# A change to a kernel

A Trainium2 kernel in raw Bass. Each change is traced through the code before it is run; then its result is given, and at the end why.

## The inputs

From the reference program:

~~~python
kernel_name = 'mk_vit_tower_postln_d2_tok_img256_r4_8ef08d'
~~~

The reference program's inputs, by name, type and shape:

~~~text
x: float32 [64, 1, 84, 84]
L0_tok_W: float32 [7, 64]
L0_tok_b: float32 [64]
L0_attn_Q: float32 [64, 64]
L0_attn_K: float32 [64, 64]
L0_attn_V: float32 [64, 64]
L0_ffn_Wr: float32 [64, 8]
L0_ffn_br: float32 [8]
L0_ffn_W1: float32 [8, 64, 64]
L0_ffn_b1: float32 [8, 64]
L0_ffn_g1: float32 [8, 64]
L0_ffn_be1: float32 [8, 64]
L0_ffn_m1: float32 [8, 64]
L0_ffn_v1: float32 [8, 64]
L0_ffn_W2: float32 [8, 64, 64]
L0_ffn_b2: float32 [8, 64]
L0_ffn_g2: float32 [8, 64]
L0_ffn_be2: float32 [8, 64]
L0_ffn_m2: float32 [8, 64]
L0_ffn_v2: float32 [8, 64]
L0_ffn_Wo: float32 [8, 64, 64]
L0_ffn_bo: float32 [8, 64]
L1_attn_E: float32 [64, 256]
L1_attn_Dx: float32 [256, 64]
L1_attn_Dy: float32 [256, 64]
L1_ffn_W_gat: float32 [64, 16]
L1_ffn_att_src: float32 [4, 4]
L1_ffn_att_dst: float32 [4, 4]
L1_ffn_b_gat: float32 [16]
L1_ffn_ln_gamma: float32 [16]
L1_ffn_ln_beta: float32 [16]
L1_ffn_W1: float32 [4, 64, 128]
L1_ffn_b1: float32 [4, 128]
L1_ffn_W2: float32 [4, 128, 64]
L1_ffn_b2: float32 [4, 64]
L1_ffn_edge_index: int32 [2, 262144]
~~~

## The kernel

This version passes the check below. Parts that the changes do not touch are left out, as marked.

~~~python
from contextlib import ExitStack
import numpy as np
import concourse.bass as bass
from concourse import mybir
ALU = mybir.AluOpType
ACT = mybir.ActivationFunctionType
F32 = mybir.dt.float32
BF16 = mybir.dt.bfloat16
I32 = mybir.dt.int32
AX_X = mybir.AxisListType.X
B, IMG = 64, 84
T, D = 64, 64
NTOK = B * T
P = 128
NC = NTOK // P
TILE = 512
NT = NTOK // TILE
CPT = TILE // P
# ... lines 19 to 89 left out
    def __init__(self, eng, sem, base=0):
        self.eng, self.sem, self.base, self.n = eng, sem, base, 0
# ... lines 92 to 108 left out
    st = ExitStack()
    st.sb = lambda name, shape, dt=F32: st.enter_context(nc.sbuf_tensor(name, shape, dt))
    st.sem = lambda name: new_semaphore(nc, G, name)
    return st
def new_semaphore(nc, G, name):
    G.semaphores.append(nc.alloc_semaphore(name=name))
# ... lines 115 to 119 left out
    G.semaphores = []
# ... lines 121 to 123 left out
    def __init__(self, st, name, x, out, sq, xc=None):
# ... lines 125 to 167 left out
class ToFeatures:
# ... lines 169 to 173 left out
    def tensor(self, pe, G):
        for k in range(NT):
            if self.per:
                pe.wait_ge(self.ready, k * CPT // LC + 1)
            for i in range(CPT):
                ins = pe.transpose(G.bank[k][0:D, i * P:(i + 1) * P], self.src[:, k * CPT + i, :], G.ident[:, :])
            ins.then_inc(self.turned, 1)
    def scalar(self, act, G):
        for k in range(0, NT, 2):
            act.wait_ge(self.turned, k + 1)
            act.copy(self.dst[:, k * TILE:(k + 1) * TILE], G.bank[k][0:D, :]).then_inc(self.kept_act, 1)
    def vector(self, dve, G):
        for k in range(1, NT, 2):
            dve.wait_ge(self.turned, k + 1)
            dve.tensor_copy(self.dst[:, k * TILE:(k + 1) * TILE], G.bank[k][0:D, :]).then_inc(self.kept_dve, 1)
    def wait(self, eng):
        eng.wait_ge(self.kept_act, NT // 2)
        eng.wait_ge(self.kept_dve, NT // 2)
def tokens_and_counts(nc, G, A):
    with stage(nc, G) as st:
# ... lines 194 to 210 left out
        zero = st.sb("zero_weights", [P, P], BF16)
# ... lines 212 to 242 left out
        with nc.Block() as block:
            @block.sync
            def _(sp):
# ... lines 246 to 252 left out
                sp.dma_start(G.ident[:, :], A["c_ident"]).then_inc(c_in, 16)
            @block.scalar
            def _(act):
# ... lines 256 to 261 left out
                act.copy(srcf[:, :], e_i[:, 0, :]).then_inc(float_s, 1)
                act.copy(dstf[:, :], e_i[:, 1, :]).then_inc(float_s, 1)
                act.wait_ge(lo_ready, 1)
                act.copy(lo[:, :], e_i[:, 1, :]).then_inc(float_s, 1)
                act.wait_ge(key_ready, 1)
                act.activation(G.keys[:, CAND:CAND + EW], srcf[:, :], ACT.Copy, bias=-1.0).then_inc(float_s, 1)
                for k in range(4):
                    act.wait_ge(wj_mm, k + 1)
                    act.copy(Wj[:, 8 * k:8 * k + 8, :], G.bank[4 + k][0:IMG, :]).then_inc(wj_kept, 1)
                for k in range(4):
                    act.wait_ge(rows_mm, k + 1)
                    act.copy(Y[:, :, 16 * k:16 * k + 16, :].rearrange("w v b i -> w b v i"),
# ... lines 274 to 304 left out
            def _(pe):
# ... lines 306 to 327 left out
                def count(u):
                    for e in range(W):
                        ins = pe.matmul(G.bank[0][:, 0:64], hot[u][:, :, e], hot[u][:, 64:P, e], start=False,
                                        stop=True, skip_group_check=True)
# ... lines 332 to 335 left out
                pe.matmul(G.bank[0][:, 0:64], zero[:, :], zero[:, 0:64], start=True, stop=True)
# ... lines 337 to 352 left out
            def _(dve):
                o = Steps(dve, own)
                dve.memset(zero[:, :], 0.0).then_inc(zero_s, 1)
# ... lines 356 to 412 left out
                    ins.then_inc(split_s, 1)
                dve.wait_ge(far_mm, 1)
                o.then(dve.tensor_copy(G.n_far[:, :], G.bank[1][:, 0:NC]))
def batch_rounds(G, eng):
    return (eng.value_load(G.rounds[0:1, 0:1], min_val=1, max_val=EW // 16),
            eng.value_load(G.batches[0:1, 0:1], min_val=1, max_val=EW // SORTED))
def scatter_round(G, A, pool, j, scat):
    for t in range(16 * j, 16 * j + 16):
        pool.indirect_dma_start(A["slots"], bass.IndirectOffsetOnAxis(ap=G.slot_idx[:, t:t + 1], axis=0),
                                G.slot_key[:, t:t + 1], None, bounds_check=NSLOT - 1,
                                oob_is_err=False).then_inc(scat, 16)
def scatter_last_batch(G, A, pool, scat, rounds):
    m, n = batch_rounds(G, pool)
    for j in rounds:
        with pool.If(m - n * RB > j - RB):
            scatter_round(G, A, pool, j, scat)
def wait_for_scatter(G, pool, scat, rounds):
    m, n = batch_rounds(G, pool)
    for j in rounds:
        with pool.If(m - n * RB > j - RB):
            if j == rounds[-1]:
                pool.wait_ge(scat, 256 * len(rounds))
            else:
                with pool.If(m - n * RB < j + 2 - RB):
                    pool.wait_ge(scat, 256 * (j - rounds[0] + 1))
def attention0_and_sort(nc, G, A):
    with stage(nc, G) as st:
        Qw = st.sb("q_w", [D, D])
        Kw = st.sb("k_w", [D, D])
        IV = st.sb("ident_v", [D, 2 * D])
        GT = st.sb("g_t", [D, D])
        Z = st.sb("z", [D, NTOK])
        HV = st.sb("h_and_v", [P, NC, 2 * D])
        other = st.sb("other_image", [P, P])
        S = st.sb("scores", [P, NC, P])
        ET = st.sb("probs_t", [P, NC, P])
        nmax = st.sb("neg_max", [P, NC])
        rmax = st.sb("row_max", [P, NC])
        rsum = st.sb("row_sum", [P, NC])
        rinv = st.sb("row_inv", [P, NC])
        R = st.sb("attn_sum", [P, NC, D])
        par_in = st.sem("attn0_params_in")
        g_mm = st.sem("g_mm")
        g_kept = st.sem("g_kept")
        z_mm, z_act, hv_mm, hv_act = st.sem("z_mm"), st.sem("z_kept"), st.sem("hv_mm"), st.sem("hv_kept")
        s_mm, s_max, s_neg, s_exp = st.sem("scores_mm"), st.sem("scores_max"), st.sem("scores_neg"), st.sem("probs")
        t_mm, t_act = st.sem("probs_turned"), st.sem("probs_t_kept")
        o_mm = st.sem("attn_out_mm")
        own_a = st.sem("attn0_dve_steps")
        rinv_s = st.sem("row_inv_ready")
        ln = LayerNorm(st, "ln0", R, G.tm, S[:, 0:NC // 2, :].rearrange("p c (u d) -> p (c u) d", u=2))
        tf = ToFeatures(st, "ln0_turn", G.tm, G.hT, ln.normed, True)
        iota = st.sb("bins_iota", [P, P], BF16)
        later_f = st.sb("later_f32", [P, P])
        later = st.sb("later", [P, P], BF16)
        upto = st.sb("upto", [P, P], BF16)
        zero = st.sb("zero_bf", [P, P], BF16)
        ones = st.sb("ones_bf", [P, P], BF16)
        none = st.sb("empty_slots", [P, PART])
        sk = st.sb("sorted_keys", [P, SORTED])
        k_i = st.sb("key_i", [P, SORTED], I32)
        full_i = st.sb("bin_raw_i", [P, SORTED], I32)
        bin_i = st.sb("bin_i", [P, SORTED], I32)
        loc_i = st.sb("loc_i", [P, SORTED], I32)
        pad = st.sb("pad_f", [P, SORTED])
        pad_i = st.sb("pad_i", [P, SORTED], I32)
        bin_f = st.sb("bin_f", [P, SORTED])
        bin_b = st.sb("bin_bf16", [P, SORTED], BF16)
        cont = st.sb("same_bin_as_before", [P, SORTED])
        pos = st.sb("place_in_run", [P, SORTED])
        rank = st.sb("rank_f", [P, SORTED])
        rank_i = st.sb("rank_i", [P, SORTED], I32)
        hot = st.sb("bin_one_hot", [P, SORTED, P], BF16)
        prod = st.sb("rank_prod", [P, 16, P], F32)
        tmax = st.sb("bin_max", [P, 1])
        tmx = st.sb("bin_max_all", [P, 1])
        p_i = st.sb("parts_i", [P, 1], I32)
        iota_s, c_in, none_s, none_in = st.sem("iota_s"), st.sem("later_in"), st.sem("empty_ready"), st.sem("emptied")
        tri_s, own0, own, hot_s = (st.sem("triangles"), st.sem("sort_dve_setup"), st.sem("sort_dve_steps"),
                                   st.sem("bin_one_hots"))
# ... lines 493 to 499 stand in the diff
        with nc.Block() as block:
            @block.gpsimd
            def _(pool):
                pool.iota(iota[:, :], [[1, P]], base=0, channel_multiplier=0,
                          allow_small_or_imprecise_dtypes=True).then_inc(iota_s, 1)
                pool.wait_ge(none_in, 16)
                m, n = batch_rounds(G, pool)
                with pool.Fori(0, n) as b:
                    pool.wait_ge(idx_s, b + 1)
                    pool.sem_inc(seen, 1)
                    with pool.If(n - b > 1):
                        for j in range(RB):
                            scatter_round(G, A, pool, j, scat)
                        pool.wait_ge(scat, b * (16 * SORTED) + 16 * SORTED)
                        pool.sem_inc(free, 1)
                pool.wait_ge(cnt_s, 1)
                pool.partition_all_reduce(tmx[:, :], tmax[:, :], P, bass.bass_isa.ReduceOp.max).then_inc(cmax_s, 1)
                scatter_last_batch(G, A, pool, scat_last, range(0, EARLY))
                wait_for_scatter(G, pool, scat_last, range(0, EARLY))
            @block.sync
            def _(sp):
                sp.dma_start(Qw[:, :], A["L0_attn_Q"]).then_inc(par_in, 16)
                sp.dma_start(Kw[:, :], A["L0_attn_K"]).then_inc(par_in, 16)
                sp.dma_start(IV[:, 0:D], A["c_ident"][0:D, 0:D]).then_inc(par_in, 16)
                sp.dma_start(IV[:, D:2 * D], A["L0_attn_VT"]).then_inc(par_in, 16)
                sp.dma_start(other[:, :], A["c_other"]).then_inc(par_in, 16)
                sp.dma_start(later_f[:, :], A["c_later"]).then_inc(c_in, 16)
                sp.wait_ge(none_s, 1)
                sp.dma_start(A["slots"].rearrange("(p s) o -> p (s o)", p=P)[:, 0:PART], none[:, :]).then_inc(none_in, 16)
                sp.wait_ge(none_in, 16)
            @block.tensor
            def _(pe):
                pe.wait_ge(par_in, 80)
                pe.matmul(G.bank[0][0:D, 0:D], Qw[:, :], Kw[:, :], start=True, stop=True).then_inc(g_mm, 1)
                pe.wait_ge(g_kept, 1)
                for k in range(NT):
                    pe.matmul(G.bank[k][0:D, :], GT[:, :], G.hT[:, k * TILE:(k + 1) * TILE],
                              start=True, stop=True).then_inc(z_mm, 1)
                for k in range(NT):
                    pe.wait_ge(z_act, k + 1)
                    for i in range(CPT):
                        c = slice((k * CPT + i) * P, (k * CPT + i + 1) * P)
                        ins = pe.matmul(G.bank[k][:, i * P:(i + 1) * P], Z[:, c], G.hT[:, c], start=True, stop=True)
                    ins.then_inc(s_mm, 1)
                for k in range(NT):
                    pe.wait_ge(s_max, (k + 1) * CPT)
                    for i in range(CPT):
                        c = k * CPT + i
# ... lines 548 to 567 stand in the diff
                    return pe.matmul(count, weights, x, start=start, stop=True, skip_group_check=True)
                add(zero[:, :], zero[:, :], start=True)
                m, n = batch_rounds(G, pe)
                with pe.Fori(0, n) as b:
                    def count_round(j):
                        pe.wait_ge(hot_s, b * RB + (j + 1))
                        for t in range(16 * j, 16 * j + 16):
                            add(later[:, :], hot[:, t, :])
                    for j in range(ALWAYS):
                        count_round(j)
                    for js in ASKED:
                        with pe.If(m - b * RB > js[0]):
                            for j in js:
                                count_round(j)
                    add(zero[:, :], zero[:, :]).then_inc(rank_mm, 1)
                    def total_rounds(js):
                        for t in range(16 * js[0], 16 * js[-1] + 16):
                            pe.matmul(total, ones[:, :], hot[:, t, :], start=False, stop=True, skip_group_check=True)
                    total_rounds(range(ALWAYS))
# ... lines 587 to 598 stand in the diff
                act.wait_ge(g_mm, 1)
                act.copy(GT[:, :], G.bank[0][0:D, 0:D]).then_inc(g_kept, 1)
                for k in range(NT):
                    act.wait_ge(z_mm, k + 1)
                    act.copy(Z[:, k * TILE:(k + 1) * TILE], G.bank[k][0:D, :]).then_inc(z_act, 1)
                for k in range(NT):
                    act.wait_ge(hv_mm, k + 1)
                    act.copy(HV[:, k * CPT:(k + 1) * CPT, :], G.bank[k][:, :]).then_inc(hv_act, 1)
                for k in range(NT):
                    act.wait_ge(s_neg, k + 1)
                    for c in range(k * CPT, (k + 1) * CPT):
                        act.activation(S[:, c, :], S[:, c, :], ACT.Exp, bias=nmax[:, c:c + 1],
# ... lines 611 to 617 stand in the diff
            def _(dve):
                dve.memset(none[:, :], -1.0).then_inc(none_s, 1)
                dve.memset(ones[:, :], 1.0)
                dve.memset(zero[:, :], 0.0).then_inc(tri_s, 1)
                f0 = Steps(dve, own0)
                dve.wait_ge(c_in, 16)
                dve.tensor_copy(later[:, :], later_f[:, :])
                dve.tensor_scalar(upto[:, :], later_f[:, :], -1.0, 1.0, ALU.mult, ALU.add).then_inc(tri_s, 1)
                f0.mark(dve.memset(cont[:, 0:1], 0.0))
                f0.wait()
                dve.wait_ge(iota_s, 1)
                m, n = batch_rounds(G, dve)
                wide = dve.value_load(G.wide[0:1, 0:1], min_val=0, max_val=1)
                def rounds_of(o, b, work):
                    for j in range(ALWAYS):
                        work(j)
                    o.wait()
                    dve.sem_inc(seen_dve, 1)
                    for js in ASKED:
                        at, j = o.n, js[0]
                        with dve.If(m - b * RB > j):
                            for i in js:
                                work(i)
                            o.wait()
                            dve.sem_inc(seen_dve, 1)
                        with dve.If(m - b * RB < j + 1):
                            dve.wait_ge(o.sem, o.base + at)
                            dve.sem_inc(o.sem, o.n - at)
                def sort_batch(o, b):
                    def sort_round(keys):
                        def work(j):
                            for h in range(2):
                                top = sk[:, 16 * j + 8 * h:16 * j + 8 * h + 8]
                                o.then(dve.max(top, keys))
                                dve.sem_inc(seen_dve, 1)
                                o.then(dve.match_replace(keys, top, keys, -1.0))
                                dve.sem_inc(seen_dve, 1)
                        return work
                    o.then(dve.memset(sk[:, :], -1.0))
                    dve.sem_inc(seen_dve, 1)
                    for is_wide, keys in ((0, cand), (1, both)):
                        at = o.n
                        with dve.If(wide > 0) if is_wide else dve.If(wide < 1):
                            rounds_of(o, b, sort_round(keys))
                        with dve.If(wide < 1) if is_wide else dve.If(wide > 0):
                            dve.wait_ge(o.sem, o.base + at)
                            dve.sem_inc(o.sem, o.n - at)
                    o.wait()
                sort_batch(f0, 0)
                oa = Steps(dve, own_a)
                dve.memset(G.ln_eps[:, :], LN_EPS)
                dve.wait_ge(par_in, 80)
                for k in range(NT):
                    dve.wait_ge(s_mm, k + 1)
                    for i in range(CPT):
                        c = k * CPT + i
                        ins = dve.tensor_tensor_reduce(out=S[:, c, :], in0=G.bank[k][:, i * P:(i + 1) * P],
                                                       in1=other[:, :], scale=1.0, scalar=-3e38, op0=ALU.add,
                                                       op1=ALU.max, accum_out=rmax[:, c:c + 1])
                        ins.then_inc(s_max, 1)
                    dve.wait_ge(s_max, (k + 1) * CPT)
                    dve.tensor_scalar(nmax[:, k * CPT:(k + 1) * CPT], rmax[:, k * CPT:(k + 1) * CPT], -1.0, None,
                                      ALU.mult).then_inc(s_neg, 1)
                with dve.Fori(0, n) as b:
                    o = Steps(dve, own, b * PER)
                    o.then(dve.memset(rank[:, :], 0.0))
                    o.mark(dve.tensor_scalar(pad[:, :], sk[:, :], 0.0, None, ALU.is_lt))
                    o.then(dve.tensor_copy(k_i[:, :], sk[:, :]))
                    o.then(dve.tensor_scalar(full_i[:, :], k_i[:, :], 17, None, ALU.arith_shift_right))
                    dve.wait_ge(sum_mm, b)
                    o.mark(dve.tensor_copy(bin_f[:, :], full_i[:, :]))
                    o.then(dve.tensor_copy(bin_b[:, :], full_i[:, :]))
                    dve.sem_inc(seen_dve, 1)
                    def one_hots(j):
                        c = slice(16 * j, 16 * j + 16)
                        o.then(dve.tensor_tensor(hot[:, c, :], iota[:, :].unsqueeze(1).to_broadcast([P, 16, P]),
                                                 bin_b[:, c].unsqueeze(2).to_broadcast([P, 16, P]), ALU.is_equal))
                        dve.sem_inc(hot_s, 1)
                    for j in range(ALWAYS):
                        one_hots(j)
                    dve.sem_inc(seen_dve, 1)
                    for js in ASKED:
                        here = o.n
                        with dve.If(m - b * RB > js[0]):
                            for j in js:
                                one_hots(j)
                            dve.sem_inc(seen_dve, 1)
# ... lines 705 to 725 left out
                    dve.sem_inc(seen_dve, 1)
# ... lines 727 to 735 left out
                    dve.sem_inc(read_s, 1)
# ... lines 737 to 741 left out
                    with dve.If(n - b > 1):
                        sort_batch(o, b + 1)
                        dve.sem_inc(seen_dve, 1)
# ... lines 745 to 749 left out
                dve.wait_ge(sum_mm, n)
                dve.tensor_tensor_reduce(out=prod[:, 0, :], in0=G.bank[7][:, 0:P], in1=G.ident[:, :], scale=1.0,
# ... lines 752 to 764 left out
                dve.wait_ge(s_exp, NC)
                oa.then(dve.reciprocal(rinv[:, :], rsum[:, :]))
                for k in range(4):
                    c = slice(8 * k, 8 * k + 8)
                    dve.wait_ge(o_mm, k + 1)
                    oa.then(dve.tensor_tensor(R[:, c, :], G.bank[k][:, :].rearrange("p (c d) -> p c d", d=D),
                                             rinv[:, c].unsqueeze(2).to_broadcast([P, 8, D]), ALU.mult))
                    oa.then(dve.tensor_tensor(R[:, c, :], R[:, c, :], HV[:, c, 0:D], ALU.add))
                ln.vector(dve)
                tf.vector(dve, G)
def experts0(nc, G, A):
    with stage(nc, G) as st:
# ... lines 777 to 806 left out
        l1_mm, l1_s, l2_mm, l2_s, gw_s, o_mm, o_s = (st.sem("e0_l1_mm"), st.sem("e0_l1_relu"), st.sem("e0_l2_mm"),
# ... lines 808 to 811 left out
        G.middle_written = st.sem("slots_written_1")
        NW = 6 + 2 * NPAIR
        with nc.Block() as block:
# ... lines 815 to 834 left out
            def _(pe):
# ... lines 836 to 841 left out
                pe.transpose(G.bank[6][0:EXP0, 0:P], gate[:, :], G.ident[:, :]).then_inc(gT_mm, 1)
# ... lines 843 to 860 left out
                def out(k):
# ... lines 862 to 864 left out
                    for i in range(CPT):
# ... lines 866 to 869 left out
                    ins.then_inc(o_mm, 1)
                N = NT * NPAIR
# ... lines 872 to 878 left out
                out(NT - 1)
                tf.tensor(pe, G)
            @block.scalar
            def _(act):
# ... lines 883 to 891 left out
                N = NT * NPAIR
# ... lines 893 to 909 left out
            def residual(dve, k):
                dve.wait_ge(o_mm, k + 1)
                c = slice(k * CPT, (k + 1) * CPT)
                dve.tensor_tensor(R[:, c, :], G.bank[4 + k % 2][:, 0:CPT * D].rearrange("p (c d) -> p c d", d=D),
                                  G.tm[:, c, :], ALU.add).then_inc(o_s, 1)
            @block.vector
            def _(dve):
# ... lines 917 to 940 left out
                for n in range(NT * NPAIR):
                    k, q = n // NPAIR, n % NPAIR
                    dve.wait_ge(l2_s, n + 1)
                    if q == 0 and k >= 2:
                        dve.wait_ge(o_mm, k - 1)
# ... lines 946 to 950 left out
                residual(dve, NT - 1)
                dve.wait_ge(o_s, NT)
# ... lines 953 to 957 left out
def sort_list(G, dve, o, rounds, seen=None):
# ... lines 959 to 971 left out
def attention1(nc, G, A):
    with stage(nc, G) as st:
# ... lines 974 to 979 left out
        CH = [NC, P]
# ... lines 981 to 986 left out
        total = st.sb("step_total", CH)
# ... lines 988 to 994 left out
        u_mm, u_s, sum_mm = st.sem("u_mm"), st.sem("u_relu"), st.sem("sum_mm")
# ... lines 996 to 1001 left out
        G.table_out = st.sem("table_out")
# ... lines 1003 to 1014 left out
        with nc.Block() as block:
# ... lines 1016 to 1038 left out
            def _(pe):
                pe.wait_ge(par_in, 64)
                pe.wait_ge(ones_s, 1)
                def sums(k):
                    pe.wait_ge(u_s, 2 * k + 2)
                    for c in range(k * CPT, (k + 1) * CPT):
# ... lines 1045 to 1049 left out
                for k in range(NT):
# ... lines 1051 to 1058 left out
                sums(NT - 1).then_inc(sum_mm, 1)
                pe.wait_ge(rate_s, 1)
                def spread(k):
                    for i in range(CPT):
                        c = k * CPT + i
                        ins = pe.matmul(G.bank[2 * (k % 2) + i // 2][:, (i % 2) * 2 * P:(i % 2 + 1) * 2 * P],
                                        G.ident[0:NC, c:c + 1].to_broadcast([NC, P]),
# ... lines 1066 to 1069 left out
                for k in range(NT):
# ... lines 1071 to 1073 left out
                    for i in range(CPT):
                        c = slice((k * CPT + i) * P, (k * CPT + i + 1) * P)
# ... lines 1076 to 1079 left out
                    if k + 2 < NT:
# ... lines 1081 to 1089 left out
                for k in range(NT):
# ... lines 1091 to 1119 left out
            def _(act):
                for n in range(2 * NT):
# ... lines 1122 to 1132 left out
            def _(dve):
# ... lines 1134 to 1150 left out
                dve.wait_ge(sum_mm, 1)
# ... lines 1152 to 1162 left out
                o.mark(dve.tensor_copy(by_image(total, 0, 1), by_image(u, 0, 1)))
                o.mark(dve.tensor_tensor(by_image(total, 1, T), by_image(grown, 0, T - 1), by_image(u, 1, T),
                                         ALU.add))
                o.wait()
                o.then(dve.tensor_scalar(total[:, :], total[:, :], L1_EPS, None, ALU.max))
                o.then(dve.reciprocal(rates[:, 0, :], total[:, :]))
# ... lines 1169 to 1171 left out
                def mask(k):
                    dve.wait_ge(st_mm, k + 1)
                    dve.tensor_tensor(SM[:, k * CPT:(k + 1) * CPT, :],
                                      G.bank[4 + k % 4][:, :].rearrange("p (c t) -> p c t", t=P),
                                      decay[:, :].unsqueeze(1).to_broadcast([P, CPT, P]), ALU.mult).then_inc(sm_s, 1)
                for k in range(NT):
# ... lines 1178 to 1194 left out
                mask(NT - 1)
# ... lines 1196 to 1202 left out
                for n in range(2 * NT):
# ... lines 1204 to 1279 left out
def graph_and_experts(nc, G, A):
    with stage(nc, G) as st:
        sb, sem = st.sb, st.sem
# ... lines 1283 to 1322 left out
        before = sb("expert_before", [P, 16])
# ... lines 1324 to 1329 left out
        gat, seen, seen_dve = sem("rows_gathered"), sem("pool_seen"), sem("dve_seen")
# ... lines 1331 to 1341 left out
        with nc.Block() as block:
# ... lines 1343 to 1385 left out
            def _(pe):
                pe.wait_ge(e_in, 80)
                pe.wait_ge(ones_s, 1)
                def layer2(k):
                    pe.wait_ge(gelu_s, EXP1 * (k + 1))
                    for h in range(2):
# ... lines 1392 to 1396 left out
                        for i in range(2):
                            for e in range(EXP1):
                                ins = pe.matmul(G.bank[6 + h][:, (i * EXP1 + e) * D:(i * EXP1 + e + 1) * D],
                                                HH[:, k % 2, e, (2 * h + i) * P:(2 * h + i + 1) * P], W2[:, e, :],
                                                start=False, stop=True, skip_group_check=True)
                        ins.then_inc(l2_mm, 1)
                for k in range(NT):
# ... lines 1404 to 1411 left out
                layer2(NT - 1)
            def keep_experts(act, k):
                for n in (2 * k, 2 * k + 1):
                    act.wait_ge(l2_mm, n + 1)
                    act.copy(G.xo[:, 2 * n:2 * n + 2, :], G.bank[6 + n % 2][:, :]).then_inc(x_s, 1)
            @block.scalar
            def _(act):
# ... lines 1419 to 1421 left out
                for n in range(NT * EXP1):
# ... lines 1423 to 1430 left out
                keep_experts(act, NT - 1)
# ... lines 1432 to 1444 left out
            def _(dve):
# ... lines 1446 to 1492 left out
                with dve.Fori(0, n) as k:
                    f = Steps(dve, own, k * PER)
                    with dve.If(k > 0):
                        r = Steps(dve, sort_s, k * RPP)
                        dve.wait_ge(list_in, 16 * k)
                        dve.sem_inc(seen_dve, 1)
                        sort_list(G, dve, r, range(PART // 8), seen_dve)
# ... lines 1500 to 1533 left out
                    dve.wait_ge(x_s, 2 * NT)
# ... lines 1535 to 1649 left out
def program(nc, A):
# ... lines 1651 to 1653 left out
    G = Shared()
    with stage(nc, G) as st:
        G.bank = [st.enter_context(nc.psum_tensor(f"bank{i}", [P, TILE], F32)) for i in range(8)]
        G.hT = st.sb("h_features", [D, NTOK])
        G.ident = st.sb("ident", [P, P])
        G.ln_eps = st.sb("ln_eps", [P, 1])
        G.rounds = st.sb("sort_rounds", [P, 1], I32)
        G.wide = st.sb("keys_are_left", [P, 1], I32)
        G.batches = st.sb("sort_batches", [P, 1], I32)
        G.slot_key = st.sb("slot_key", [P, SORTED])
        G.slot_idx = st.sb("slot_index", [P, SORTED], I32)
        G.passes = st.sb("graph_passes", [P, 1], I32)
        G.groups = st.sb("first_groups", [P, 1], I32)
        G.n_bin = st.sb("n_bin", [P, 1])
        G.n_far = st.sb("n_far", [P, NC])
        G.keys = st.sb("edge_keys_then_tokens", [P, CAND + EW])
        G.tm = G.keys[:, 0:NC * D].rearrange("p (c d) -> p c d", d=D)
        tokens_and_counts(nc, G, A)
        G.raw = st.sb("list_raw", [P, PART])
        G.sorted = st.sb("list_sorted", [P, PART])
        G.valid = st.sb("list_valid", [P, PART])
        G.key_i = st.sb("list_key_i", [P, PART], I32)
        G.place_i = st.sb("list_place_i", [P, PART], I32)
        G.src_i = st.sb("list_src_i", [P, PART], I32)
# ... lines 1678 to 1680 left out
        G.gathered = st.sb("gathered", [P, PART, ROW])
        G.tab = st.sb("node_rows_own", [P, NC, ROW])
        attention1(nc, G, A)
        graph_fill(nc, G, A)
        G.far = st.sb("far_row", [P, ROW])
        G.gates = st.sb("gates", [P, NC, EXP1])
        G.xo = st.sb("expert_out", [P, NC, EXP1 * D])
# ... lines 1688 to 1721 left out
~~~

## The check

Each version is built for the chip and then run in the instruction-level simulator with its race detector on. The run must end, and the outputs must be finite and agree with the reference within bounds. A version can fail by a data race, a semaphore race, a deadlock, NaN or inf, wrong values, a read of memory that it has not written, or a refusal by the build. The simulator fills memory that was never written with NaN and refuses most reads of bytes that still belong to an earlier tile.

## Change 1, to the kernel above

~~~diff
--- before.py
+++ after.py
@@ -493,7 +493,7 @@
         rank_mm, read_s, sum_mm = st.sem("rank_mm"), st.sem("ranks_read"), st.sem("totals_mm")
         idx_s, scat, free = st.sem("slot_index_ready"), st.sem("slots_written"), st.sem("slot_buffers_free")
         cnt_s, cmax_s, seen = st.sem("bin_counted"), st.sem("bin_max_ready"), st.sem("slot_index_seen")
-        seen_pe, seen_dve = st.sem("ranks_read_seen"), st.sem("sort_dve_seen")
+        seen_dve = st.sem("sort_dve_seen")
         PER = 512
         cand, both = G.keys[:, 0:CAND], G.keys[:, :]
         scat_last = st.sem("slots_written_0")
@@ -548,20 +548,8 @@
                         ins = pe.matmul(G.bank[k][:, i * P:(i + 1) * P], G.hT[:, c * P:(c + 1) * P], IV[:, :],
                                         start=True, stop=True)
                     ins.then_inc(hv_mm, 1)
-                for k in range(NT):
-                    pe.wait_ge(s_exp, (k + 1) * CPT)
-                    pe.wait_ge(hv_act, k + 1)
-                    for i in range(CPT):
-                        ins = pe.transpose(G.bank[k][:, i * P:(i + 1) * P], S[:, k * CPT + i, :], G.ident[:, :])
-                    ins.then_inc(t_mm, 1)
-                for k in range(4):
-                    pe.wait_ge(t_act, 2 * k + 2)
-                    for i in range(8):
-                        c = 8 * k + i
-                        ins = pe.matmul(G.bank[k][:, i * D:(i + 1) * D], ET[:, c, :], HV[:, c, D:2 * D],
-                                        start=True, stop=True)
-                    ins.then_inc(o_mm, 1)
                 pe.wait_ge(tri_s, 2)
+                pe.wait_ge(hv_act, NT)
                 count, total = G.bank[6][:, 0:P], G.bank[7][:, 0:P]
                 pe.matmul(total, zero[:, :], zero[:, :], start=True, stop=True)
                 def add(weights, x, start=False):
@@ -587,12 +575,26 @@
                     for js in ASKED:
                         with pe.If(m - b * RB > js[0]):
                             total_rounds(js)
-                    pe.wait_ge(read_s, b + 1)
-                    pe.sem_inc(seen_pe, 1)
                     with pe.If(n - b > 1):
+                        pe.wait_ge(read_s, b + 1)
                         for t in range(SORTED):
                             add(upto[:, :], hot[:, t, :])
-                    add(zero[:, :], zero[:, :]).then_inc(sum_mm, 1)
+                    pe.matmul(total, zero[:, :], zero[:, :], start=False, stop=True, skip_group_check=True
+                              ).then_inc(sum_mm, 1)
+                for k in range(NT):
+                    pe.wait_ge(s_exp, (k + 1) * CPT)
+                    if k >= 6:
+                        pe.wait_ge(t_act, k - 5)
+                    for i in range(CPT):
+                        ins = pe.transpose(G.bank[k % 6][:, i * P:(i + 1) * P], S[:, k * CPT + i, :], G.ident[:, :])
+                    ins.then_inc(t_mm, 1)
+                for k in range(4):
+                    pe.wait_ge(t_act, NT)
+                    for i in range(8):
+                        c = 8 * k + i
+                        ins = pe.matmul(G.bank[k][:, i * D:(i + 1) * D], ET[:, c, :], HV[:, c, D:2 * D],
+                                        start=True, stop=True)
+                    ins.then_inc(o_mm, 1)
                 tf.tensor(pe, G)
             @block.scalar
             def _(act):
@@ -611,7 +613,7 @@
                                        accum_out=rsum[:, c:c + 1]).then_inc(s_exp, 1)
                 for k in range(NT):
                     act.wait_ge(t_mm, k + 1)
-                    act.copy(ET[:, k * CPT:(k + 1) * CPT, :], G.bank[k][:, :]).then_inc(t_act, 1)
+                    act.copy(ET[:, k * CPT:(k + 1) * CPT, :], G.bank[k % 6][:, :]).then_inc(t_act, 1)
                 ln.scalar(act, G.ln_eps[:, 0:1])
                 tf.scalar(act, G)
             @block.vector
~~~

### Trace

1. The diff, hunk by hunk.
 - Declarations: semaphore `seen_pe` goes, `seen_dve` stays.
 - PE, before the sort loop: the transposes (S into banks 0 to 7, `t_mm`) and the output matmuls (banks 0 to 3, `o_mm`) leave. `pe.wait_ge(hv_act, NT)` is added ahead of the banks 6 and 7 work.
 - PE, end of the loop body: `pe.wait_ge(read_s, b + 1)` moves inside `pe.If(n - b > 1)`, the increment of `seen_pe` goes, and the zero matmul carrying `sum_mm` targets `total` (bank 7) instead of `count` (bank 6).
 - PE, after the loop: transposes into bank k % 6 with a `t_act` wait from k = 6, then output matmuls after `t_act >= NT`.
 - ACT: the ET copy reads `G.bank[k % 6]`.

2. Removed name. The two printed uses of `seen_pe` are its declaration and the PE increment, and both go. The deleted increment followed a wait and stood directly in front of an `If`. Now the wait is inside the `If`, and the next PE instruction is `add(upto[:, :], hot[:, 0, :])`. The guarded matmul is therefore directly behind its wait.

3. Banks 6 and 7 at loop entry. NT = 8, CPT = 4. The hv matmuls wrote bank 6 at k = 6 and bank 7 at k = 7, and ACT reads them with `act.copy(HV[...], G.bank[k][:, :]).then_inc(hv_act, 1)`. Could the first `total` matmul hit bank 7 while ACT still reads it? Formerly the output matmuls' wait for `t_act` 8 covered this. Now `pe.wait_ge(hv_act, NT)` needs all eight copies. DVE's score reads of banks 6 and 7 finished before hv, through `s_max` 28 and 32. The entry is ordered.

4. Can that wait stall for ever? ACT reaches the hv copies after the Z copies, which need `z_mm`, already issued by PE. Each hv copy needs `hv_mm` k + 1, also issued before the new wait. Nothing in that chain depends on the sort. `tri_s` 2 comes from DVE's setup, before its first sort. No cycle arises here.

5. Loop, first trip with n = 3, b = 0. PE waits `hot_s` per round, adds into bank 6, and ends with the zero add that increments `rank_mm` to 1. It then adds totals into bank 7. The condition 3 > 1 holds, so it waits `read_s >= 1` before the `upto` adds write bank 6. DVE's rank read of bank 6 lies in left-out lines, but the printed `dve.sem_inc(read_s, 1)` in the same body is the signal that guards it. The bank 7 zero matmul then raises `sum_mm` to 1.

6. Middle trip, b = 1. DVE waits `sum_mm >= 1` before it rewrites `bin_b` and, after it, `hot`. Does the moved increment still cover PE's reads of `hot`? It is issued after both `total_rounds` and the `upto` matmuls. The Trainium skill's TensorE page states that matmuls start and complete in program order, so all those reads are finished. `read_s` 2 guards the second set of `upto` adds.

7. Last trip, b = 2. The condition 1 > 1 is false, so PE never waits for `read_s` 3. After `rank_mm` 3, PE issues totals and the zero matmul, all in bank 7. Could they collide with DVE's read of bank 6? Under the old target (`count`) the zero add would have, but the new target is another bank. `sum_mm` is 3 and DVE's closing `dve.wait_ge(sum_mm, n)` is met. With n = 1 the same path is taken on the only trip.

8. Semaphore counts. Can `read_s` run ahead of a wait? The b + 2 increment sits in DVE's next trip, which passes `dve.wait_ge(sum_mm, b + 1)`, issued by PE only after the `read_s` wait. The last increment has no waiter in this stage and no later wait in it. `sum_mm` keeps one increment a trip from one engine. `hot_s` counts are unchanged in PE's part; the skipped-round increments of DVE are left out.

9. Accumulation bits. The PSUM page warns that a `start=True` matmul clears bits over a whole bank and quadrants. Each of banks 6 and 7 has one such matmul, both before the loop. The new zero matmul has `start=False`, adds 0.0 to [P, P], and its operands `zero` are [P, P] BF16 in SBUF, already used so by the first `total` matmul. The skip flag is given. It is legal, and the values in bank 7 do not change.

10. Transposes after the loop. k = 0 to 5 write banks 0 to 5. Last readers there: ACT's hv copies, closed by `hv_act` 8. k = 6 writes bank 0 after `t_act >= 1`, ACT's copy of k = 0; k = 7 writes bank 1 after `t_act >= 2`, the copy of k = 1. ACT reads `k % 6`, so k = 6 reads bank 0 after `t_mm` 7 and k = 7 reads bank 1 after `t_mm` 8. The indices match on both sides.

11. Is the late overlap with DVE a bank conflict? PE no longer holds for `read_s` in the last trip, so it may transpose while DVE reads bank 6 for ranks or bank 7 for `prod`. Transposes use banks 0 to 5 and output matmuls 0 to 3, so neither bank is touched. The modulus of six is what keeps them apart.

12. S, ET and HV. S must stay intact until the late transposes. LayerNorm's scratch aliases S[:, 0:16], but `ln.vector(dve)` follows DVE's wait for `o_mm` 4, issued after every transpose. ET is complete at `t_act` 8; HV is complete at `hv_act` 8. Output matmul k = 0 overwrites bank 0 only after ACT's copy of k = 6, since the wait is for all eight.

13. `tf.tensor` writes banks 0 to 7, including 7 and also 6, whose last DVE reads are no longer followed by a PE wait on `read_s`. It waits `self.ready`, passed as `ln.normed`. The LayerNorm body is left out, but it normalises R, which DVE finishes after its bank 7 read and the R reads of banks 0 to 3. DVE's final-trip `read_s` increment and the `Steps` waits stand before that. Banks 4 and 5 are closed by `t_act` 8.

14. Deadlock with the later `o_mm`. DVE waits `s_exp` 32 and `o_mm` only after its loop; ACT's exps need `s_neg`, produced before DVE's loop. PE's loop needs DVE's `hot_s` and `read_s`, which do not need `t_mm` or `o_mm`. ACT blocks on `t_mm` during the loop and owes nothing to it in the printed lines.

15. Weighing: no fault was found. The riskiest new access is the transpose set and final zero matmul running beside DVE's last rank read of bank 6; the `total` target and `G.bank[k % 6]` close it, with `pe.wait_ge(hv_act, NT)` closing the entry. Residual doubt lies in the left-out DVE loop lines and the LayerNorm body. The forecast is that the version passes.

Verdict before the run: it passes the check (chance of passing: 88 in 100).

### Result

The version passed the check.

## Why change 1 passed

A near version failed with a data race:

~~~text
PsumBankConflict: PSUM bank conflict (core 0): PE WRITE(bank6) and the earlier DVE READ(bank6) both use PSUM bank 6, partitions 0-31, and nothing orders them: the earlier instruction is DVE instruction #1251 and engine PE is only synchronized with DVE instructions through #1147.
Prior Instruction I-5015 : DVE TENSOR_TENSOR_REDUCE out=[dt.float32@rank_prod_set+1792:[[2048, 128], [1, 128]], dt.float32@rank_f_set+46:[[256, 128], [1, 1]]] in=[dt.float32@bank6_set:[[512, 128], [1, 128]], dt.bfloat16@bin_one_hot_set+5888:[[32768, 128], [1, 128]], 0, 1] isa_opcode=174 verify=True op_name=TENSOR_TENSOR_REDUCE rd1_en=True subdim=0 shape=CustomDveShape.TTSS imm2=0.0 row=2 perf_max=0 stateful=False 
[cut]
~~~

From that version to this one:

~~~diff
--- before.py
+++ after.py
@@ -580,5 +580,6 @@
                         for t in range(SORTED):
                             add(upto[:, :], hot[:, t, :])
-                    add(zero[:, :], zero[:, :]).then_inc(sum_mm, 1)
+                    pe.matmul(total, zero[:, :], zero[:, :], start=False, stop=True, skip_group_check=True
+                              ).then_inc(sum_mm, 1)
                 for k in range(NT):
                     pe.wait_ge(s_exp, (k + 1) * CPT)
~~~

The easiest place to break was the last trip of PE's sort loop. `pe.wait_ge(read_s, b + 1)` now stands inside `pe.If(n - b > 1)`, so on that trip PE does not wait for DVE's rank reads of bank 6. After `rank_mm`, every PE write there must therefore avoid bank 6. `total_rounds` writes `total`, bank 7, and so does the matmul that carries `sum_mm`.

The near version ended the trip with `add(zero[:, :], zero[:, :]).then_inc(sum_mm, 1)`, and `add` writes `count`, bank 6. Its message names a PE write and a DVE `TENSOR_TENSOR_REDUCE` from `bank6_set` into `rank_prod_set`, with PE synchronised only through #1147 while the read is #1251. The message does not print the trip, but in the code only the last one reaches that write without the `read_s` wait. The zero values do not help. The PSUM page's rule decides: two engines on one bank and quadrant must be ordered, whatever the data.

On earlier trips the `read_s` wait guards the `upto` adds. `pe.wait_ge(hv_act, NT)` orders loop entry after ACT's reads of banks 6 and 7. The later transposes use `G.bank[k % 6]` on both sides, and `t_act` orders the reuse of banks 0 and 1.

On a chip. No chip run of this version is shown, and a pass in the simulator leaves that open.

The trace in hindsight. The forecast was right. Step 7 decided it: the last trip skips `read_s` 3, and only the bank 7 target avoids the collision. The near run confirms this.

Step 4 is false in "Nothing in that chain depends on the sort": hv matmuls wait for `s_max`, which DVE raises after `sort_batch(f0, 0)`. That sort shows no wait on PE, so there is still no cycle.

Step 9 is false in "Each of banks 6 and 7 has one such matmul": each has nine earlier `start=True` matmuls, 1 for Z, 4 for scores and 4 for hv. One follows them before the loop.

Steps 5, 8, 13 and 14 rested partly on left-out lines. The pass settles those doubts for the simulator's check only on the paths that ran.

To carry over. When a wait moves into a branch, list every PSUM write the other path still makes, zero-valued matmuls that only carry a semaphore included, and check its bank against the reads that the wait used to order.
